# A change to a kernel

A Trainium2 kernel in raw Bass. Each change is traced through the code before it is run; then its result is given, and at the end why.

## The inputs

The reference program's inputs, by name, type and shape:

~~~text
L0_attn_x: float32 [4, 2048, 256]
L0_attn_qkv_w: float32 [256, 768]
L0_attn_qkv_b: float32 [768]
L0_attn_out_w: float32 [256, 256]
L0_attn_out_b: float32 [256]
L0_ffn_gate_w: float32 [16, 256]
L0_ffn_gate_bias: float32 [16]
L0_ffn_w1: float32 [16, 192, 256]
L0_ffn_w2: float32 [16, 256, 192]
L0_ffn_w3: float32 [16, 192, 256]
L0_ffn_ws1: float32 [192, 256]
L0_ffn_ws2: float32 [256, 192]
L0_ffn_ws3: float32 [192, 256]
L0_c: float32 [4, 256]
L0_wmod: float32 [256, 1536]
~~~

## The kernel

This version passes the check below. Parts that the changes do not touch are left out, as marked.

~~~python
from contextlib import ExitStack
import numpy as np
import concourse.bass as bass
from concourse import mybir
F32 = mybir.dt.float32
I32 = mybir.dt.int32
U32 = mybir.dt.uint32
BF16 = mybir.dt.bfloat16
ALU = mybir.AluOpType
ACT = mybir.ActivationFunctionType
AX = mybir.AxisListType
B, T, D, H, HD = 4, 2048, 256, 16, 16
N = B * T
NT = N // 128
E, I, G = 16, 192, 4
NE = E + 1
TOPK = 4
PARTS = 2
FIRST = (0, 32)
TILES = (32, 32)
MT = max(TILES)
NI = tuple(n * TOPK + E - 1 for n in TILES)
BIG = 1e30
EPS = 1e-5
class Queues:
    ENGINES = ("sync", "tensor", "vector", "scalar", "gpsimd")
    def __init__(self, nc, ctx):
        self.nc, self.ctx = nc, ctx
        self.q = {e: [] for e in self.ENGINES}
        self.sem, self.count = {}, {}
    def add(self, engine, fn, after=(), mark=None, dma=False):
        if mark is not None:
            if mark not in self.sem:
                self.sem[mark] = self.ctx.enter_context(self.nc.semaphore(mark))
                self.count[mark] = 0
            self.count[mark] += 16 if dma else 1
        flat = [x for t in after if t is not None for x in ([t] if isinstance(t[0], str) else t)]
        self.q[engine].append((fn, tuple(flat), mark, 16 if dma else 1))
        return None if mark is None else (mark, self.count[mark])
    def everything(self):
        return list(self.count.items())
    def pause(self, engine, tokens):
        self.q[engine].append((None, tuple(tokens), None, 0))
    def play(self, engine, eng):
        seen = {}
        for fn, after, mark, inc in self.q[engine]:
            for name, value in after:
                if seen.get(name, 0) < value:
                    eng.wait_ge(self.sem[name], value)
                    seen[name] = value
            if fn is None:
                continue
            ins = fn(eng)
            if mark is not None:
                ins.then_inc(self.sem[mark], inc)
class Arena:
    def __init__(self, nc, start):
        self.nc, self.at, self.n = nc, start, 0
    def __call__(self, name, shape, dt):
        size = int(np.prod(shape[1:])) * (2 if dt == BF16 else 4)
        size = (size + 31) // 32 * 32
        t = self.nc.alloc_sbuf_tensor_at(name, shape, dt, offset=self.at)
        self.at += size
        return t
def program(nc, x, wqk, wv, bqk, bv, wo, ob, gw, gbias, w13, w2, cT, wmod, ropec, ropes, consts, fconst, out):
    def scratch(name, shape, dt=F32):
        return nc.dram_tensor(name, shape, dt, kind="Internal").ap()
# ... lines 68 to 76 left out
    with ExitStack() as ctx:
        Q = Queues(nc, ctx)
        PB = ctx.enter_context(nc.psum_tensor("PB", [128, 8, 512], F32))
        A = Arena(nc, (int(nc.sbuf_base) + 31) // 32 * 32)
# ... lines 81 to 118 left out
        def load(dst, src, mark, after=()):
            return Q.add("sync", lambda e: e.dma_start(dst, src), after=after, mark=mark, dma=True)
# ... lines 121 to 126 left out
        def load_x(c):
            tx[c] = load(xt[:, c % 2], xch[c], f"l_x{c % 2}", [x_free[c % 2]])
# ... lines 129 to 191 left out
        now = {}
        def p_norm(c):
            s = c % 2
            for i in range(4):
                t = Q.add("vector", lambda e, i=i: e.bn_stats(st6[:, s, i, :], xt[:, s, i, :]), after=[tx[c]], mark="ln")
            for i in range(4):
                t = Q.add("vector", lambda e, i=i: e.bn_aggr(mv[:, s, i, :], st6[:, s, i, :]), after=[t], mark="ln")
            t = Q.add("vector", lambda e: e.tensor_scalar(ve[:, s, :], mv[:, s, :, 1], EPS, None, ALU.add), after=[t], mark="ln")
            now["rs", c] = Q.add("gpsimd", lambda e: e.tensor_tensor(rstd[:, s, :], ve[:, s, :], mhalf[:, :], ALU.pow),
                                 after=[t, t_k], mark="rs")
        def p_rows(c):
            s, b = c % 2, c // 4
            for i in range(4):
# ... lines 205 to 221 left out
        def p_qkv(c):
            s, b, tok = c % 2, c // 4, (c % 4) * 512
            th = now["hT", c]
            for z in (0, 1):
                tq = []
                for m in (2 * z, 2 * z + 1):
                    for f in (0, 1):
                        t = Q.add("tensor", lambda e, m=m, f=f: e.matmul(
                            PB[:, 2 + m, :], wqk_s[:, f, 128 * m:128 * m + 128], hT[:, s, f, :], start=f == 0, stop=f == 1),
                            after=[th, t_w, qk_free[m], t_gate], mark="qk")
                    tq.append(t)
                lo, hi = 2 + 2 * z, 3 + 2 * z
                C, S = rC[:, tok:tok + 512], rS[:, tok:tok + 512]
                def rot(dst, bank, tab):
                    return lambda e: e.scalar_tensor_tensor(out=dst, in0=PB[:, bank, :], scalar=bqk_s[:, bank - 2:bank - 1],
                                                            in1=tab, op0=ALU.add, op1=ALU.mult)
                for half, (tl, th_, op) in enumerate(((C, S, ALU.subtract), (S, C, ALU.add))):
                    Q.add("vector", rot(ta[:, half], lo, tl), after=[tq[0], ro[half]], mark="rot")
                    t = Q.add("vector", rot(tb[:, half], hi, th_), after=[tq[1]], mark="rot")
                    ro[half] = Q.add("gpsimd", lambda e, half=half, z=z, op=op: e.tensor_tensor(
                        r[:, s, 2 * z + half, :], ta[:, half], tb[:, half], op), after=[t, r_free[s]], mark="rsum")
                qk_free[2 * z] = qk_free[2 * z + 1] = t
# ... lines 244 to 259 left out
            now["r", c] = ro[1]
        def p_hi(c):
            s = c % 2
            t = Q.add("scalar", lambda e: e.activation(pt[:, s, 0], r[:, s], ACT.Copy), after=[now["r", c], pt_free[s]], mark="p_hi")
            r_free[s] = now["rest", c] = Q.add("gpsimd", lambda e: e.tensor_tensor(pe_[:, s], r[:, s], pt[:, s, 0], ALU.subtract),
                                               after=[t, pe_free[s]], mark="p_rest")
        def p_lo(c):
            s, b, tok = c % 2, c // 4, (c % 4) * 512
            t = Q.add("scalar", lambda e: e.activation(pt[:, s, 1], pe_[:, s], ACT.Copy), after=[now["rest", c]], mark="p_mid")
            t = pe_free[s] = Q.add("vector", lambda e: e.tensor_tensor(pt[:, s, 2], pe_[:, s], pt[:, s, 1], ALU.subtract),
                                   after=[t], mark="p_lo")
            for z in (0, 1):
                for k in range(3):
                    for half in (0, 1):
                        dst = parts_d[b, :, z, k, 8 * half:8 * half + 8, tok:tok + 512]
                        pt_free[s] = Q.add("sync", lambda e, k=k, z=z, half=half, dst=dst: e.dma_start(
                            dst, pt[:, s, k, 2 * z + half, :]), after=[t], mark=f"w_p{s}", dma=True)
        stages = (p_norm, p_rows, p_qkv, p_hi, p_lo)
        for it in range(16 + len(stages) - 1):
            for d in reversed(range(len(stages))):
                if 0 <= it - d < 16:
                    stages[d](it - d)
        done_p = Q.everything()
        A.at = phase_start
        L = A("L", [128, NT, 16], F32)
        sidu = A("sidu", [128, NT, 4], U32)
        wts = A("wts", [128, NT, 4], F32)
        tile_e = [A(f"tile_e{p}", [1, NI[p] + 1], I32) for p in range(PARTS)]
        gw_s = A("gw_s", [128, 2, 16], F32)
        gbB = A("gbB", [128, 16], F32)
        FC = MT + NI[0] + 1 + 1 + 2 * E
        fc_s = A("fc_s", [128, FC], F32)
        osb = A("osb", [128, 2, 512], F32)
        d16 = A("d16", [128, 2, 16], F32)
        r16 = A("r16", [128, 2, 16], F32)
        rden = A("rden", [128, 2, 512], F32)
        mx = A("mx", [128, 4, 16, 4], F32)
        nm = A("nm", [128, 4, 16], F32)
        nh = A("nh", [16, 2, 2, 128], BF16)
        XI = 5
# ... lines 300 to 302 left out
        lT = A("lT", [128, 2, 128], F32)
# ... lines 304 to 309 left out
        R = {n: A(n, [128, MT, 16], F32) for n in ("sg", "sb_", "rk", "cm", "sa")}
        R["selb"] = A("selb", [128, MT, 16], BF16)
        R["wsum"] = A("wsum", [128, MT], F32)
        R.update({n: A(n, [128, 16], F32) for n in ("cnt", "ntile", "zidx", "zpad")})
        R["cend"] = A("cend", [128, 2, 16], F32)
        R["zidu"] = A("zidu", [128, PARTS, 16], U32)
        R["utri"] = A("utri", [128, 128], BF16)
        R["onesb"] = A("onesb", [128, 128], BF16)
        on_at = A.at
        ON = A("ON", [128, 4, T], F32)
        qo_at = A.at
        QO = A("QO", [98, 3, 4, T], BF16)
        ko_at = A.at
        KO = A("KO", [98, 3, 4, T], BF16)
        v_at = A.at
        V = A("V", [128, 2, 16, 68], F32)
        NP = 5
        P = A("P", [128, NP, 2, 512], F32)
        for e in Q.ENGINES:
            Q.pause(e, done_p)
        t_mx = Q.add("vector", lambda e: e.memset(mx[:, :, :, :], -3.0e38), mark="a_mx")
        t_ones = Q.add("gpsimd", lambda e: e.memset(KO[96:98, :, :, :], 1.0), mark="a_ones")
        t_o0 = Q.add("vector", lambda e: e.memset(PB[:, 7, :], 0.0), mark="a_o0")
        Q.pause("vector", [t_mx, t_o0])
        def load_g(g, after):
            b, h0, s = g // 4, 4 * (g % 4), (g + 2) % 3
            for dst, z, plan in ((QO, 0, ((0, 0, 3), (48, 0, 2), (80, 0, 1))),
                                 (KO, 1, ((0, 0, 1), (16, 0, 1), (32, 0, 1), (48, 1, 1), (64, 1, 1), (80, 2, 1)))):
                for row, k, n in plan:
                    t = load(dst[row:row + 16 * n, s], parts_d[b, h0:h0 + 4, z, k:k + n].rearrange("h k d t -> (k d) h t"), f"l_g{s}", after)
            return t
        def load_v(g, after):
            return load(V[:, g % 2], v_d[g // 4, g % 4], f"l_v{g % 2}", after)
        units = [0]
        unit_read = []
        unit_banks = [4, 5, 6]
        bank7 = [None]
        def unit_bank():
            u = units[0]
            units[0] += 1
            if len(unit_banks) == 1:
                return 7, bank7[0] if bank7[0] is not None else unit_read[u - 1]
            n = len(unit_banks)
            return unit_banks[u % n], unit_read[u - n] if u >= n else None
        def unit_done(t):
            unit_read.append(t)
            if len(unit_banks) == 1:
                bank7[0] = None
        nm_dma = {}
        loaded = {}
        loaded_v = {}
        def max_units(g):
            s = (g + 2) % 3
            for j in range(4):
                for t in range(16):
                    n_all = 128 * (t + 1)
                    for kc in range((n_all + 511) // 512):
                        def emit(j=j, t=t, kc=kc, n=min(512, n_all - 512 * kc), last=512 * kc + 512 >= n_all):
                            bank, free = unit_bank()
                            tk = Q.add("tensor", lambda e: e.matmul(
                                PB[:, bank, 0:n], QO[0:96, s, j, 128 * t:128 * t + 128],
                                KO[0:96, s, j, 512 * kc:512 * kc + n], start=True, stop=True),
                                after=[loaded[g], free], mark="s")
                            if last:
                                tk = Q.add("tensor", lambda e: e.matmul(
                                    PB[:, bank, n - 128:n], identb[:, :], m1[:, :], start=False, stop=True,
                                    skip_group_check=True), mark="s")
                            unit_done(Q.add("vector", lambda e: e.tensor_reduce(
                                mx[:, j, t, kc:kc + 1], PB[:, bank, 0:n], AX.X, ALU.max), after=[tk], mark="mx"))
                        yield emit
                def fin(j=j):
                    now["nm"] = Q.add("vector", lambda e: e.tensor_reduce(nm[:, j, :], mx[:, j], AX.X, ALU.max, negate=True),
                                      after=[unit_read[-1]], mark="nm")
                yield fin
                def turn(j=j):
                    bank, free = unit_bank()
                    tk = Q.add("tensor", lambda e: e.transpose(PB[0:16, bank, 0:128], nm[:, j, :], ident[:, :]),
                               after=[now["nm"], free], mark="s")
                    tk = Q.add("vector", lambda e: e.tensor_copy(nh[:, j % 2, 0, :], PB[0:16, bank, 0:128]),
                               after=[tk, nm_dma.get((g, j - 2) if j > 1 else (g - 1, j + 2))], mark="nh")
                    tk = Q.add("vector", lambda e: e.tensor_tensor(nh[:, j % 2, 1, :], PB[0:16, bank, 0:128], nh[:, j % 2, 0, :],
                                                                   ALU.subtract), after=[tk], mark="mx")
                    unit_done(tk)
                    for k in (0, 1):
                        nm_dma[g, j] = Q.add("gpsimd", lambda e, k=k: e.dma_start(
                            QO[96 + k:97 + k, s, j, :].rearrange("o (t q) -> o t q", q=128),
                            nh[:, j % 2, k, :]), after=[tk, loaded[g]], mark=f"w_nm{j}", dma=True)
                yield turn
        on_tok = {}
        proj_tok = {}
        xin_free = [None] * XI
# ... lines 401 to 405 left out
        x1_tok, h2_tok, l_tok = {}, {}, {}
        t_rt = load(gw_s[:, :, :], gw.rearrange("(k p) n -> p k n", p=128), "l_rt")
        t_rt = load(fc_s[:, :], fconst, "l_rt")
        t_rt = load(gbB[:, :], gbias.partition_broadcast(128), "l_rt")
        def o_load(b, t):
            i = 16 * b + t
            if t == 0:
                now["ga", b] = load(gaB[:, :], mod_d[0, b].partition_broadcast(128), "l_ga", [gaB_free[0]])
                now["mod", b] = load(modB[:, :, :], mod_d[2:4, b].partition_broadcast(128), "l_mb", [modB_free[0]])
            now["xi", i] = load(xin[:, i % XI], x[128 * i:128 * i + 128, :], f"l_xi{i % XI}", [xin_free[i % XI]])
        def o_proj(b, t):
            i = 16 * b + t
            bank, free = unit_bank()
            for gi in range(4):
                tk = Q.add("tensor", lambda e, gi=gi: e.matmul(
                    PB[:, bank, 0:256], ON[:, gi, 128 * t:128 * t + 128], wo_s[:, gi, :], start=gi == 0, stop=gi == 3),
                    after=[free, on_tok[b, 3, t // 4]], mark="s")
            proj_tok[b, t] = tk
            now["xo", i] = Q.add("vector", lambda e: e.tensor_tensor(xo[:, i % 2], PB[:, bank, 0:256], obB[:, :], ALU.add),
                                 after=[tk, xo_free[i % 2]], mark="xo")
            unit_done(now["xo", i])
        def o_x1(b, t):
            i = 16 * b + t
            tk = Q.add("gpsimd", lambda e: e.tensor_tensor(xo[:, i % 2], xo[:, i % 2], gaB[:, :], ALU.mult),
                       after=[now["xo", i], now["ga", b]], mark="xg")
            gaB_free[0] = tk
            tk = Q.add("gpsimd", lambda e: e.tensor_tensor(xin[:, i % XI], xo[:, i % 2], xin[:, i % XI], ALU.add),
                       after=[tk, now["xi", i]], mark="x1")
            xo_free[i % 2] = now["x1", i] = tk
            x1_tok[i] = Q.add("sync", lambda e: e.dma_start(x1_d[128 * i:128 * i + 128, :], xin[:, i % XI]), after=[tk],
                              mark=f"w_x1{i % XI}", dma=True)
        def o_stat(b, t):
            i = 16 * b + t
            k = i % 2
            tk = Q.add("vector", lambda e: e.bn_stats(st6f[:, k], xin[:, i % XI]), after=[now["x1", i]], mark="ln2")
            tk = Q.add("vector", lambda e: e.bn_aggr(mvf[:, k], st6f[:, k]), after=[tk, now.get(("xn2", i - 2))], mark="ln2")
            tk = Q.add("vector", lambda e: e.tensor_scalar(vef[:, k:k + 1], mvf[:, k, 1:2], EPS, None, ALU.add), after=[tk, now.get(("rs2", i - 2))], mark="ln2")
            now["rs2", i] = Q.add("gpsimd", lambda e: e.tensor_tensor(rsf[:, k:k + 1], vef[:, k:k + 1], mhalf[:, 0:1], ALU.pow),
                                  after=[tk, now.get(("xn2", i - 2))], mark="rs2")
        def o_h2(b, t):
            i = 16 * b + t
            k, k3 = i % 2, i % 3
            tk = Q.add("vector", lambda e: e.tensor_scalar(
                h2t[:, k3], xin[:, i % XI], mvf[:, k, 0:1], rsf[:, k:k + 1], ALU.subtract, ALU.mult),
                after=[now["rs2", i], h2_free[k3]], mark="xn2")
            now["xn2", i] = tk
            xin_free[i % XI] = (tk, x1_tok[i])
            tk = Q.add("gpsimd", lambda e: e.tensor_tensor(h2t[:, k3], h2t[:, k3], modB[:, 1], ALU.mult), after=[tk, now["mod", b]], mark="md2")
            tk = Q.add("gpsimd", lambda e: e.tensor_tensor(h2t[:, k3], h2t[:, k3], modB[:, 0], ALU.add), after=[tk], mark="md2")
            modB_free[0] = now["h2", i] = tk
            h2_tok[i] = Q.add("sync", lambda e: e.dma_start(h2_d[128 * i:128 * i + 128, :], h2t[:, k3]), after=[tk],
                              mark=f"w_h2{k3}", dma=True)
        def o_turn(b, t):
            i = 16 * b + t
            bank, free = unit_bank()
            for f in (0, 1):
                tk = Q.add("tensor", lambda e, f=f: e.transpose(
                    PB[:, bank, 128 * f:128 * f + 128], h2t[:, i % 3, 128 * f:128 * f + 128], ident[:, :]),
                    after=[now["h2", i], free], mark="s")
            h2_free[i % 3] = (tk, h2_tok[i])
            now["lT", i] = Q.add("scalar", lambda e: e.activation(
                lT[:, :, :], PB[:, bank, 0:256].rearrange("p (f q) -> p f q", f=2), ACT.Copy), after=[tk, lT_free[0]], mark="lT")
            unit_done(now["lT", i])
        def o_logits(b, t):
            i = 16 * b + t
            bank, free = unit_bank()
            for f in (0, 1):
                tk = Q.add("tensor", lambda e, f=f: e.matmul(PB[:, bank, 0:16], lT[:, f, :], gw_s[:, f, :],
                                                             start=f == 0, stop=f == 1), after=[now["lT", i], t_rt, free], mark="s")
            lT_free[0] = tk
            l_tok[i] = Q.add("vector", lambda e: e.tensor_copy(L[:, i, :], PB[:, bank, 0:16]), after=[tk], mark="L")
            unit_done(l_tok[i])
        o_stages = (o_load, o_proj, o_x1, o_stat, o_h2, o_turn, o_logits)
        def project(b):
            for it in range(16 + len(o_stages) - 1):
                for d in reversed(range(len(o_stages))):
                    if 0 <= it - d < 16 and o_stages[d] is not None:
                        o_stages[d](b, it - d)
                        yield
        st_read = [None, None]
        p_read = [None] * NP
        np_ = [0]
        o_free = [t_o0]
        osb_free = [None, None]
        d16_free = [None, None]
        r16_free = [None, None]
        rd_free = [None, None]
        nchunk = [0]
        done_g = {}
        pend = []
        late = []
        def tick(n=1):
            for _ in range(n):
                for x_ in list(late):
                    x_[0] -= 1
                    if x_[0] <= 0:
                        late.remove(x_)
                        x_[1]()
        def st_one(g, p, c, kt, jj, pb):
            s, j = (g + 2) % 3, 2 * p + jj
            q0 = max(c * 512, kt * 128)
            n = (c + 1) * 512 - q0
            diag = kt >= 4 * c
# ... lines 509 to 515 left out
            if diag:
                te = Q.add("gpsimd", lambda e: e.affine_select(
                    out=P[:, pb, :, 0:128], in_=P[:, pb, :, 0:128], compare_op=ALU.is_ge, fill=0.0, base=0,
                    pattern=[[0, 2], [1, 128]], channel_multiplier=-1), after=[te], mark="cut")
            return pb, te, q0 - c * 512, n
        def pv(g, c, kt, pair):
# ... lines 522 to 524 left out
            for j in range(4):
                pb, te, o0, n = pair[j // 2]
                tk = Q.add("tensor", lambda e, j=j, pb=pb, o0=o0, n=n: e.matmul(
                    PB[32 * j:32 * j + 17, 7, o0:512], V[:, g % 2, kt, 17 * j:17 * j + 17], P[:, pb, j % 2, 0:n],
                    start=kt == 0, stop=True, skip_group_check=True),
                    after=[pair[0][1], pair[1][1], loaded_v[g], o_free[0] if kt == 0 else None], mark="pv")
            for pb, *_ in pair:
                p_read[pb] = tk
# ... lines 533 to 538 left out
            def invert():
                t2 = d16_free[ob_] = Q.add("vector", lambda e: e.reciprocal(r16[:, ob_, :], d16[:, ob_, :]),
                                           after=[t1, r16_free[ob_]], mark="rd")
                t3 = r16_free[ob_] = Q.add("sync", lambda e: e.dma_start(
                    rd_d[ch].rearrange("j (a f) -> (j a) f", f=16), r16[:, ob_, :]), after=[t2], mark=f"w_rd{ob_}", dma=True)
                for j in range(4):
                    t4 = load(rden[32 * j:32 * j + 32, ob_, :], rd_d[ch, j].partition_broadcast(32), f"l_rd{ob_}", [t3, rd_free[ob_]])
                now["rd", ch] = t4
            def norm():
                need = [proj_tok[b - 1, 4 * c + i] for i in range(4)] if b > 0 else []
                ton = Q.add("gpsimd", lambda e: e.tensor_tensor(
                    ON[:, gi, 512 * c:512 * c + 512], osb[:, ob_], rden[:, ob_], ALU.mult), after=[now["rd", ch], toc, *need], mark="on")
                osb_free[ob_] = rd_free[ob_] = ton
                on_tok[b, gi, c] = ton
            late.append([4, invert])
            late.append([8, norm])
            return tk
        def group(g, pump):
            mu = list(max_units(g + 1)) if g < 15 else []
            done = [0]
            def unit(limit):
                if done[0] < min(limit, len(mu)):
                    mu[done[0]]()
                    done[0] += 1
            for i, (c, kt) in enumerate([(c, kt) for c in range(4) for kt in range(4 * c + 4)]):
                want = min(len(mu), -(-len(mu) * (i + 1) // 38))
                pbs = [(np_[0] + k) % NP for k in (0, 1)]
                np_[0] += 2
                st_one(g, 0, c, kt, 0, pbs[0])
                unit(want)
                p0 = st_one(g, 0, c, kt, 1, pbs[0])
                unit(want)
                if len(pend) == 2:
                    g_, *rest = pend.pop(0)
                    done_g[g_] = pv(g_, *rest)
                unit(want)
                st_one(g, 1, c, kt, 0, pbs[1])
                unit(want)
                p1 = st_one(g, 1, c, kt, 1, pbs[1])
                while done[0] < want:
                    unit(want)
                pend.append((g, c, kt, (p0, p1)))
                if i >= 2:
                    for x_ in pump:
                        x_[1] += x_[2]
                        while x_[1] >= 1:
                            x_[1] -= 1
                            next(x_[0], None)
                tick()
                if i == 9 and 0 < g and g + 2 < 16:
                    loaded[g + 2] = load_g(g + 2, [done_g[g - 1]])
                if i == 9 and g < 15:
                    loaded_v[g + 1] = load_v(g + 1, [done_g[g - 1]] if g > 0 else [])
                if g == 15 and 9 <= i < 9 + 3 * len(w_parts) and i % 3 == 0:
                    load_w13(w_parts[(i - 9) // 3])
        for g in range(3):
# ... lines 595 to 600 left out
        def load_w13(part):
            lo, hi = part
            for f in (0, 1):
                t_ew["w13"] = load(W13[f][:, lo:hi], w13[f, :, lo:hi], "l_ew", [done_g[14]])
# ... lines 605 to 608 left out
        hs_free = [None] * 3
        flat = {n: R[n][:, :, :].rearrange("p t e -> p (t e)") for n in ("sg", "rk", "sa")}
        hs = [flat["sg"][:, 0:256], flat["sg"][:, 256:512], flat["rk"][:, 0:256]]
        zr = flat["sa"][:, 0:256]
        hs_n = [0]
        def route(p):
            T0, PT = FIRST[p], TILES[p]
            sg, sb_, rk, cm, sa, selb = (R[n][:, 0:PT, :] for n in ("sg", "sb_", "rk", "cm", "sa", "selb"))
            gs, gt, gr, slot = sa[:, :, 0:4], sa[:, :, 4:8], sa[:, :, 8:12], sg
            wsum = R["wsum"][:, 0:PT]
            cnt, ntile, zidx, zpad = (R[n][:, :] for n in ("cnt", "ntile", "zidx", "zpad"))
            cend = R["cend"]
            n_i = NI[p] + 1
            tie, tic = (cm.rearrange("p t e -> p (t e)")[0:1, n_i * k:n_i * k + n_i] for k in (0, 1))
            k128, tix = fc_s[:, 0:PT], fc_s[0:1, MT:MT + n_i]
            o = MT + NI[0] + 1
            iotas, spare = fc_s[:, o:o + 1], fc_s[:, o + 1 + E * p:o + 1 + E * p + E]
            if p == 0:
                t_on = Q.add("gpsimd", lambda e: e.memset(R["onesb"][:, :], 1.0), mark="f_o")
                ready["ut"] = Q.add("gpsimd", lambda e: e.affine_select(
                    out=R["utri"][:, :], in_=R["onesb"][:, :], compare_op=ALU.is_gt, fill=0.0, base=0, pattern=[[1, 128]],
                    channel_multiplier=-1), after=[t_on], mark="f_u")
            last = [(l_tok[T0 + PT - 1], *([*ready["slots", p - 1], ready["z", p - 1], t_tail[p - 1]] if p else []))]
            def vec(fn, *more):
                last[0] = Q.add("vector", fn, after=[last[0], *more], mark="rt")
            last[0] = Q.add("scalar", lambda e: e.activation(sg, L[:, T0:T0 + PT, :], ACT.Exp, scale=-1.0),
                            after=[last[0]], mark="sge")
            vec(lambda e: e.tensor_scalar(rk, sg, 1.0, None, ALU.add))
            vec(lambda e: e.reciprocal(sg, rk))
            yield
            vec(lambda e: e.tensor_tensor(sb_, sg, gbB[:, :].unsqueeze(1).broadcast_to([128, PT, 16]), ALU.add), t_rt)
            m4 = sb_.rearrange("p t (g m) -> p t g m", m=4)
            first = True
            for a in range(4):
                for c in range(a + 1, 4):
                    vec(lambda e, a=a, c=c, d=gs if first else gt: e.tensor_tensor(d, m4[:, :, :, a], m4[:, :, :, c], ALU.add))
                    if not first:
                        vec(lambda e: e.tensor_tensor(gs, gs, gt, ALU.max))
                    first = False
                    yield
            vec(lambda e: e.memset(gr, 0.0))
            vec(lambda e: e.memset(rk, 0.0))
            def ranks(vals, rank, tmp, n):
                for d in range(1, n):
                    lo, hi = vals[:, :, 0:n - d], vals[:, :, d:n]
                    vec(lambda e, lo=lo, hi=hi, d=d: e.tensor_tensor(tmp[:, :, 0:n - d], lo, hi, ALU.is_ge))
                    vec(lambda e, d=d: e.tensor_tensor(rank[:, :, d:n], rank[:, :, d:n], tmp[:, :, 0:n - d], ALU.add))
                    vec(lambda e, d=d: e.scalar_tensor_tensor(
                        out=rank[:, :, 0:n - d], in0=rank[:, :, 0:n - d], scalar=1.0, in1=tmp[:, :, 0:n - d],
                        op0=ALU.add, op1=ALU.subtract))
                    yield
            yield from ranks(gs, gr, gt, 4)
            vec(lambda e: e.tensor_scalar(gr, gr, 2.0, None, ALU.is_lt))
            vec(lambda e: e.tensor_scalar(gt, gr, -1.0, BIG, ALU.add, ALU.mult))
            vec(lambda e: e.tensor_tensor(m4, m4, gr.unsqueeze(3).broadcast_to([128, PT, 4, 4]), ALU.mult))
            vec(lambda e: e.tensor_tensor(m4, m4, gt.unsqueeze(3).broadcast_to([128, PT, 4, 4]), ALU.add))
            yield
            yield from ranks(sb_, rk, cm, 16)
            vec(lambda e: e.tensor_scalar(selb, rk, 4.0, None, ALU.is_lt))
            t_sel = last[0]
            vec(lambda e: e.tensor_tensor(cm, selb, sg, ALU.mult))
            vec(lambda e: e.tensor_reduce(wsum, cm, AX.X, ALU.add))
            vec(lambda e: e.tensor_scalar(wsum, wsum, 1e-20, None, ALU.add))
            vec(lambda e: e.reciprocal(wsum, wsum))
            vec(lambda e: e.tensor_tensor(cm, cm, wsum.unsqueeze(2).broadcast_to([128, PT, 16]), ALU.mult))
            vec(lambda e: e.tensor_scalar(cm, cm, 2.5, None, ALU.mult))
            yield
            for lo in range(0, PT, 32):
                n = min(32, PT - lo)
                for mat, dst in ((R["onesb"], sa), (R["utri"], slot)):
                    bank, free = unit_bank()
                    tk = Q.add("tensor", lambda e, lo=lo, n=n, mat=mat, bank=bank: e.matmul(
                        PB[:, bank, 0:16 * n], mat[:, :], selb[:, lo:lo + n, :].rearrange("p t e -> p (t e)"), start=True, stop=True),
                        after=[t_sel, ready["ut"], free], mark="s")
                    vec(lambda e, lo=lo, n=n, dst=dst, bank=bank: e.tensor_copy(
                        dst[:, lo:lo + n, :], PB[:, bank, 0:16 * n].rearrange("p (t e) -> p t e", e=16)), tk)
                    unit_done(last[0])
                    yield
            vec(lambda e: e.tensor_tensor(slot, slot, sa, ALU.subtract))
            bufs = [sa, sb_]
            d = 1
            while d < PT:
                a_, b_ = bufs
                vec(lambda e, a_=a_, b_=b_, d=d: e.tensor_copy(b_[:, 0:d, :], a_[:, 0:d, :]))
                vec(lambda e, a_=a_, b_=b_, d=d: e.tensor_tensor(b_[:, d:PT, :], a_[:, d:PT, :], a_[:, 0:PT - d, :], ALU.add))
                bufs = [b_, a_]
                d *= 2
                yield
            inc, other = bufs
            vec(lambda e: e.tensor_tensor(slot, slot, inc, ALU.add))
            vec(lambda e: e.tensor_copy(cnt, inc[:, PT - 1, :]))
            ticmp = other.rearrange("p t e -> p (t e)").rearrange("p (e t) -> p e t", e=16)
            vec(lambda e: e.tensor_tensor(ticmp, cnt.unsqueeze(2).broadcast_to([128, 16, PT]),
                                          k128.unsqueeze(1).broadcast_to([128, 16, PT]), ALU.is_gt), t_rt)
            vec(lambda e: e.tensor_reduce(ntile, ticmp, AX.X, ALU.add))
            yield
            vec(lambda e: e.tensor_copy(cend[:, 0, :], ntile))
            cur, d = 0, 1
            while d < 16:
                vec(lambda e, cur=cur, d=d: e.tensor_copy(cend[:, 1 - cur, 0:d], cend[:, cur, 0:d]))
                vec(lambda e, cur=cur, d=d: e.tensor_tensor(cend[:, 1 - cur, d:16], cend[:, cur, d:16], cend[:, cur, 0:16 - d], ALU.add))
                cur, d = 1 - cur, 2 * d
            ce_, base = cend[:, cur, :], cend[:, 1 - cur, :]
            vec(lambda e: e.tensor_tensor(base, ce_, ntile, ALU.subtract))
            vec(lambda e: e.tensor_scalar(base, base, 128.0, None, ALU.mult))
            yield
            vec(lambda e: e.tensor_tensor(slot, slot, base.unsqueeze(1).broadcast_to([128, PT, 16]), ALU.add))
            vec(lambda e: e.tensor_tensor(zidx, base, cnt, ALU.add))
            vec(lambda e: e.scalar_tensor_tensor(out=zidx, in0=zidx, scalar=iotas, in1=spare, op0=ALU.add, op1=ALU.subtract))
            vec(lambda e: e.scalar_tensor_tensor(out=zpad, in0=ntile, scalar=128.0, in1=cnt, op0=ALU.mult, op1=ALU.subtract))
            vec(lambda e: e.tensor_scalar(zpad, zpad, iotas, None, ALU.is_gt))
            vec(lambda e: e.tensor_tensor(zidx, zidx, zpad, ALU.mult))
            vec(lambda e: e.tensor_tensor(R["zidu"][:, p, :], zidx, spare, ALU.add))
            ready["zi", p] = last[0]
            yield
            sidx = other.rearrange("p t e -> p (t e)")[:, 0:4 * PT].rearrange("p (t j) -> p t j", j=4)
            for j in range(TOPK):
                for src, dst in ((slot, sidx[:, :, j]), (cm, wts[:, T0:T0 + PT, j])):
                    vec(lambda e, src=src, j=j: e.scalar_tensor_tensor(
                        out=inc, in0=rk, scalar=float(j), in1=src, op0=ALU.is_equal, op1=ALU.mult))
                    vec(lambda e, dst=dst: e.tensor_reduce(dst, inc, AX.X, ALU.add))
                yield
            vec(lambda e: e.tensor_copy(sidu[:, T0:T0 + PT, :], sidx))
            ready["idx", p] = last[0]
            vec(lambda e: e.memset(tie, 0.0))
            for z in range(E):
                vec(lambda e, z=z: e.tensor_scalar(tic, tix, ce_[0:1, z:z + 1], None, ALU.is_ge))
                vec(lambda e: e.tensor_tensor(tie, tie, tic, ALU.add))
                if z % 3 == 2:
                    yield
            vec(lambda e: e.tensor_copy(tile_e[p][:, :], tie))
            ready["rt", p] = last[0]
            yield
        def scatter(p):
            ends = {}
            rows = {}
            t_z = Q.add("gpsimd", lambda e: e.memset(zr, 0.0), after=[ready["rt", p]], mark="f_z")
            for z in range(TILES[p] * TOPK, NI[p] + 1):
                t_tail[p] = Q.add("sync", lambda e, z=z: e.dma_start(xg_d[p][128 * z:128 * z + 128, :], zr),
                                  after=[t_z], mark=f"w_t{p}", dma=True)
            yield
            def fetch(t_):
                i, k = FIRST[p] + t_, (hs_n[0] + t_) % 3
                rows[t_] = load(hs[k], h2_d[128 * i:128 * i + 128, :], f"l_hs{k}", [h2_tok[i], hs_free[k], ready["rt", p]])
            fetch(0)
            fetch(1)
            for z in range(E):
                ready["z", p] = Q.add("gpsimd", lambda e, z=z: e.indirect_dma_start(
                    xg_d[p][:, :], bass.IndirectOffsetOnAxis(R["zidu"][:, p, z:z + 1], 0), zr, None),
                    after=[ready["zi", p], t_tail[p], t_z], mark=f"w_z{p}", dma=True)
                yield
            for t_ in range(TILES[p]):
                i, k = FIRST[p] + t_, (hs_n[0] + t_) % 3
                for j in range(TOPK):
                    ends[k] = hs_free[k] = Q.add("gpsimd", lambda e, i=i, j=j, k=k: e.indirect_dma_start(
                        xg_d[p][:, :], bass.IndirectOffsetOnAxis(sidu[:, i, j:j + 1], 0), hs[k], None),
                        after=[ready["idx", p], ready["z", p], rows[t_]], mark=f"w_s{p}{k}", dma=True)
                    yield
                if t_ + 2 < TILES[p]:
                    fetch(t_ + 2)
            hs_n[0] += TILES[p]
            ready["slots", p] = tuple(ends.values())
        def chain(*gens):
            for f in gens:
                yield from f
        def drain(f):
            for _ in f:
                pass
        part0 = chain(route(0), scatter(0))
        for g in range(16):
            pump = []
            if g % 4 == 0 and g > 0:
                pump.append([project(g // 4 - 1), 0.0, 6])
            if 9 <= g <= 14 and g != 12:
                pump.append([part0, 0.0, 0.6 if g < 11 else 1.6])
            group(g, pump)
            if g % 4 == 0 and g > 0:
                drain(pump[0][0])
        drain(part0)
        for x_ in pend:
            t_end = pv(*x_)
            tick()
        while late:
            tick()
        A.at = qo_at + NE * 2 * I * 4
        W2 = [A("W20", [128, NE, 256], F32)]
        GB = A("GB", [128, 4, 256], F32)
        assert A.at <= ko_at
        A.at = ko_at + NE * 2 * I * 4
        W2.append(A("W21", [128, NE, 256], F32))
        xT = A("xT", [128, 2, 2, 128], F32)
        yo = A("yo", [128, 2, 256], F32)
# ... lines 801 to 806 left out
        XS = 6
# ... lines 808 to 823 left out
        ha_free = [None] * 2
        ht_free = [tuple(unit_read[-3:])] * 2
        haT_free = [t_end] * 2
        y_free = [tuple(unit_read[-3:])]
        yo_free = [None] * 2
        xs_free = [t_end] * XS
        written = {}
        regs = {}
        def job_load(n, job):
            kind, p, i = job
            src, after = (xg_d[p], [ready["slots", p]]) if kind == "x" else (h2_d, [h2_tok[i]])
            if kind == "s":
                now["xs", i] = load(xs[:, n % XS], x1_d[128 * i:128 * i + 128, :], f"l_x1{n % XS}", [x1_tok[i], xs_free[n % XS]])
            return load(xq[:, n % 3], src[128 * i:128 * i + 128, :], f"l_q{n % 3}", [*after, xq_free[n % 3]])
        def job_in(n, job, tl):
            k = n % 2
            for f in (0, 1):
                t = Q.add("tensor", lambda e, f=f: e.transpose(PB[:, k, 128 * f:128 * f + 128], xq[:, n % 3, 128 * f:128 * f + 128], ident[:, :]),
                          after=[tl, xT_psum[k]], mark="jt")
            xq_free[n % 3] = t
            t = Q.add("scalar", lambda e: e.activation(xT[:, k], PB[:, k, 0:256].rearrange("p (f q) -> p f q", f=2), ACT.Copy),
                      after=[t, xT_free[k]], mark="xT")
            xT_psum[k] = t
            return t
        RB = 8
        def expert_of(job, eng):
            kind, p, i = job
            if kind != "x":
                return None
            if (p, i) not in regs:
                n = min(RB, NI[p] + 1 - i)
                half = i // RB % 2 * RB
                eng.load(pe_regs[half:half + n], tile_e[p][0:1, i:i + n])
                for j in range(n):
                    regs[p, i + j] = eng.snap(pe_regs[half + j], min_val=0, max_val=E)
            return regs[p, i]
# ... lines 860 to 865 left out
                def mm(e, f=f):
                    ex = expert_of(job, e)
                    w = W13[f][:, E, :] if ex is None else W13[f][:, bass.ds(ex, 1), :]
                    return e.matmul(PB[:, 2 + k, 0:2 * I], xT[:, k, f, :], w, start=f == 0, stop=f == 1)
# ... lines 870 to 876 left out
        def job_turn(n, job, th):
            k = n % 2
            Q.add("tensor", lambda e: e.transpose(PB[:, 4 + k, 0:128], ha[:, k, 0:128], ident[:, :]), after=[th, ht_free[k]], mark="ht")
            t = Q.add("tensor", lambda e: e.transpose(PB[0:64, 4 + k, 128:256], ha[:, k, 128:192], ident[:, :]), mark="ht")
            ha_free[k] = t
            Q.add("scalar", lambda e: e.activation(haT[:, k, 0, :], PB[:, 4 + k, 0:128], ACT.Copy), after=[t, haT_free[k]], mark="haT")
            t = Q.add("scalar", lambda e: e.activation(haT[0:64, k, 1, :], PB[0:64, 4 + k, 128:256], ACT.Copy), mark="haT")
            ht_free[k] = t
            return t
# ... lines 886 to 888 left out
            def mm(e, half):
                ex = expert_of(job, e)
                rows = slice(0, 128) if half == 0 else slice(0, 64)
                w = W2[half][rows, E, :] if ex is None else W2[half][rows, bass.ds(ex, 1), :]
                return e.matmul(PB[:, 6, 0:256], haT[rows, k, half, :], w, start=half == 0, stop=half == 1)
# ... lines 894 to 912 left out
        yg_free = [t_end] * 2
        def collect(p):
            wy = [written["y", p, k] for k in (0, 1)]
            if p == 0:
                wy += [proj_tok[3, t_] for t_ in range(16)]
            rows = {}
            def fetch(t_):
                i, k = FIRST[p] + t_, t_ % 2
                for j in range(TOPK):
                    rows[t_] = Q.add("gpsimd", lambda e, j=j: e.indirect_dma_start(
                        yg[:, k, j, :], None, y_d[p][:, :], bass.IndirectOffsetOnAxis(sidu[:, i, j:j + 1], 0)),
                        after=[*wy, ready["idx", p], yg_free[k]], mark=f"l_yg{k}", dma=True)
            fetch(0)
            for t_ in range(TILES[p]):
                i, k = FIRST[p] + t_, t_ % 2
                if t_ + 1 < TILES[p]:
                    fetch(t_ + 1)
                yield
                used = None
                if p > 0:
                    while ("used", t_) not in now:
                        yield
                    used = now["used", t_]
                t = Q.add("vector", lambda e, t_=t_, i=i, k=k: e.tensor_scalar(
                    acc[:, t_, :], yg[:, k, 0, :], wts[:, i, 0:1], None, ALU.mult), after=[rows[t_], used, ready["idx", p]], mark="cb")
                for j in range(1, TOPK):
                    t = Q.add("vector", lambda e, t_=t_, i=i, k=k, j=j: e.scalar_tensor_tensor(
                        out=acc[:, t_, :], in0=yg[:, k, j, :], scalar=wts[:, i, j:j + 1], in1=acc[:, t_, :], op0=ALU.mult, op1=ALU.add),
                        after=[t], mark="cb")
                yg_free[k] = now["acc", i] = t
        lag = []
        count = [0]
        def run(jobs, *pumps):
            pumps = [[f, 0.0, rate] for f, rate in pumps]
            n0 = count[0]
            rows = {}
            def ahead(m):
                if m < len(jobs):
                    rows[m] = job_load(n0 + m, jobs[m])
            ahead(0)
            ahead(1)
            for m, job in enumerate([*jobs, None, None, None]):
                if job is not None:
                    n = count[0]
                    count[0] += 1
                    lag.append([n, job, 0, None, rows.get(m)])
                for x_ in list(lag):
                    n, jb, st_, tk, tl = x_
                    if st_ == 0:
                        x_[3] = job_in(n, jb, tl)
                        ahead(m + 2)
                    elif st_ == 1:
                        x_[3] = job_gate(n, jb, tk)
                    elif st_ == 2:
                        x_[3] = job_turn(n, jb, tk)
                    else:
                        job_down(n, jb, tk, tl)
                        lag.remove(x_)
                    x_[2] += 1
                for f in pumps:
                    f[1] += f[2]
                    while f[1] >= 1:
                        f[1] -= 1
                        next(f[0], None)
            for f in pumps:
                drain(f[0])
        routed = [[("x", p, i) for i in range(NI[p])] for p in range(PARTS)]
        run(routed[0], (chain(project(3), route(1), scatter(1)), 3))
        run(routed[1], (collect(0), 0.25))
        run([("s", p, FIRST[p] + i) for p in range(PARTS) for i in range(TILES[p])], (collect(1), 0.6))
        Q.pause("sync", [(k, v) for k, v in Q.everything() if k.startswith("w_")])
        block = ctx.enter_context(nc.Block())
        @block.sync
        def _(eng):
            Q.play("sync", eng)
        @block.tensor
        def _(eng):
            pe_regs.extend(eng.alloc_register(f"expert{j}") for j in range(2 * RB))
            Q.play("tensor", eng)
        @block.vector
        def _(eng):
            Q.play("vector", eng)
        @block.scalar
        def _(eng):
            Q.play("scalar", eng)
        @block.gpsimd
        def _(eng):
            Q.play("gpsimd", eng)
def tables():
    inv = (1.0 / (np.float32(10000.0) ** (np.arange(0, HD, 2, dtype=np.float32) / np.float32(HD)))).astype(np.float32)
# ... lines 1003 to 1013 left out
    fcon[:, MT + n] = k
    for p in range(PARTS):
        fcon[:, MT + 1 + n + E * p:MT + 1 + n + E * p + E] = (NI[p] + 1 + np.arange(E)[None, :]) * 128 + k[:, None]
    return np.ascontiguousarray(np.tile(c, (16, 1))), np.ascontiguousarray(np.tile(s, (16, 1))), cons, fcon
def kernel(L0_attn_x, L0_attn_qkv_w, L0_attn_qkv_b, L0_attn_out_w, L0_attn_out_b, L0_ffn_gate_w, L0_ffn_gate_bias,
# ... lines 1019 to 1052 left out
    args = {n: nc.dram_tensor(f"in_{n}", v.shape, mybir.dt.from_np(v.dtype), kind="ExternalInput").ap()
            for n, v in arrays.items()}
    args["out"] = nc.dram_tensor("out_0", (N, D), F32, kind="ExternalOutput").ap()
# ... lines 1056 to 1059 left out
~~~

## The check

Each version is built for the chip and then run in the instruction-level simulator with its race detector on. The run must end, and the outputs must be finite and agree with the reference within bounds. A version can fail by a data race, a semaphore race, a deadlock, NaN or inf, wrong values, a read of memory that it has not written, or a refusal by the build. The simulator fills memory that was never written with NaN and refuses most reads of bytes that still belong to an earlier tile.

## Change 1, to the kernel above

~~~diff
--- before.py
+++ after.py
@@ -274,11 +274,11 @@
                         dst = parts_d[b, :, z, k, 8 * half:8 * half + 8, tok:tok + 512]
                         pt_free[s] = Q.add("sync", lambda e, k=k, z=z, half=half, dst=dst: e.dma_start(
                             dst, pt[:, s, k, 2 * z + half, :]), after=[t], mark=f"w_p{s}", dma=True)
-        stages = (p_norm, p_rows, p_qkv, p_hi, p_lo)
-        for it in range(16 + len(stages) - 1):
-            for d in reversed(range(len(stages))):
+        stages = ((p_rows, 1), (p_qkv, 2), (p_lo, 4), (p_hi, 3), (p_norm, 0))
+        for it in range(16 + 4):
+            for stage, d in stages:
                 if 0 <= it - d < 16:
-                    stages[d](it - d)
+                    stage(it - d)
         done_p = Q.everything()
         A.at = phase_start
         L = A("L", [128, NT, 16], F32)
@@ -479,7 +479,9 @@
         def project(b):
             for it in range(16 + len(o_stages) - 1):
                 for d in reversed(range(len(o_stages))):
-                    if 0 <= it - d < 16 and o_stages[d] is not None:
+                    if 0 <= it - d < 16:
+                        while o_stages[d] is o_proj and (b, 3, (it - d) // 4) not in on_tok:
+                            yield
                         o_stages[d](b, it - d)
                         yield
         st_read = [None, None]
@@ -631,28 +633,30 @@
             last = [(l_tok[T0 + PT - 1], *([*ready["slots", p - 1], ready["z", p - 1], t_tail[p - 1]] if p else []))]
             def vec(fn, *more):
                 last[0] = Q.add("vector", fn, after=[last[0], *more], mark="rt")
+            def any_(fn, *more):
+                last[0] = Q.add("gpsimd" if p == 0 else "vector", fn, after=[last[0], *more], mark="rg" if p == 0 else "rt")
             last[0] = Q.add("scalar", lambda e: e.activation(sg, L[:, T0:T0 + PT, :], ACT.Exp, scale=-1.0),
                             after=[last[0]], mark="sge")
             vec(lambda e: e.tensor_scalar(rk, sg, 1.0, None, ALU.add))
             vec(lambda e: e.reciprocal(sg, rk))
             yield
-            vec(lambda e: e.tensor_tensor(sb_, sg, gbB[:, :].unsqueeze(1).broadcast_to([128, PT, 16]), ALU.add), t_rt)
+            any_(lambda e: e.tensor_tensor(sb_, sg, gbB[:, :].unsqueeze(1).broadcast_to([128, PT, 16]), ALU.add), t_rt)
             m4 = sb_.rearrange("p t (g m) -> p t g m", m=4)
             first = True
             for a in range(4):
                 for c in range(a + 1, 4):
-                    vec(lambda e, a=a, c=c, d=gs if first else gt: e.tensor_tensor(d, m4[:, :, :, a], m4[:, :, :, c], ALU.add))
+                    any_(lambda e, a=a, c=c, d=gs if first else gt: e.tensor_tensor(d, m4[:, :, :, a], m4[:, :, :, c], ALU.add))
                     if not first:
                         vec(lambda e: e.tensor_tensor(gs, gs, gt, ALU.max))
                     first = False
                     yield
-            vec(lambda e: e.memset(gr, 0.0))
-            vec(lambda e: e.memset(rk, 0.0))
+            any_(lambda e: e.memset(gr, 0.0))
+            any_(lambda e: e.memset(rk, 0.0))
             def ranks(vals, rank, tmp, n):
                 for d in range(1, n):
                     lo, hi = vals[:, :, 0:n - d], vals[:, :, d:n]
                     vec(lambda e, lo=lo, hi=hi, d=d: e.tensor_tensor(tmp[:, :, 0:n - d], lo, hi, ALU.is_ge))
-                    vec(lambda e, d=d: e.tensor_tensor(rank[:, :, d:n], rank[:, :, d:n], tmp[:, :, 0:n - d], ALU.add))
+                    any_(lambda e, d=d: e.tensor_tensor(rank[:, :, d:n], rank[:, :, d:n], tmp[:, :, 0:n - d], ALU.add))
                     vec(lambda e, d=d: e.scalar_tensor_tensor(
                         out=rank[:, :, 0:n - d], in0=rank[:, :, 0:n - d], scalar=1.0, in1=tmp[:, :, 0:n - d],
                         op0=ALU.add, op1=ALU.subtract))
@@ -660,8 +664,8 @@
             yield from ranks(gs, gr, gt, 4)
             vec(lambda e: e.tensor_scalar(gr, gr, 2.0, None, ALU.is_lt))
             vec(lambda e: e.tensor_scalar(gt, gr, -1.0, BIG, ALU.add, ALU.mult))
-            vec(lambda e: e.tensor_tensor(m4, m4, gr.unsqueeze(3).broadcast_to([128, PT, 4, 4]), ALU.mult))
-            vec(lambda e: e.tensor_tensor(m4, m4, gt.unsqueeze(3).broadcast_to([128, PT, 4, 4]), ALU.add))
+            any_(lambda e: e.tensor_tensor(m4, m4, gr.unsqueeze(3).broadcast_to([128, PT, 4, 4]), ALU.mult))
+            any_(lambda e: e.tensor_tensor(m4, m4, gt.unsqueeze(3).broadcast_to([128, PT, 4, 4]), ALU.add))
             yield
             yield from ranks(sb_, rk, cm, 16)
             vec(lambda e: e.tensor_scalar(selb, rk, 4.0, None, ALU.is_lt))
@@ -670,7 +674,7 @@
             vec(lambda e: e.tensor_reduce(wsum, cm, AX.X, ALU.add))
             vec(lambda e: e.tensor_scalar(wsum, wsum, 1e-20, None, ALU.add))
             vec(lambda e: e.reciprocal(wsum, wsum))
-            vec(lambda e: e.tensor_tensor(cm, cm, wsum.unsqueeze(2).broadcast_to([128, PT, 16]), ALU.mult))
+            any_(lambda e: e.tensor_tensor(cm, cm, wsum.unsqueeze(2).broadcast_to([128, PT, 16]), ALU.mult))
             vec(lambda e: e.tensor_scalar(cm, cm, 2.5, None, ALU.mult))
             yield
             for lo in range(0, PT, 32):
@@ -684,18 +688,18 @@
                         dst[:, lo:lo + n, :], PB[:, bank, 0:16 * n].rearrange("p (t e) -> p t e", e=16)), tk)
                     unit_done(last[0])
                     yield
-            vec(lambda e: e.tensor_tensor(slot, slot, sa, ALU.subtract))
+            any_(lambda e: e.tensor_tensor(slot, slot, sa, ALU.subtract))
             bufs = [sa, sb_]
             d = 1
             while d < PT:
                 a_, b_ = bufs
                 vec(lambda e, a_=a_, b_=b_, d=d: e.tensor_copy(b_[:, 0:d, :], a_[:, 0:d, :]))
-                vec(lambda e, a_=a_, b_=b_, d=d: e.tensor_tensor(b_[:, d:PT, :], a_[:, d:PT, :], a_[:, 0:PT - d, :], ALU.add))
+                any_(lambda e, a_=a_, b_=b_, d=d: e.tensor_tensor(b_[:, d:PT, :], a_[:, d:PT, :], a_[:, 0:PT - d, :], ALU.add))
                 bufs = [b_, a_]
                 d *= 2
                 yield
             inc, other = bufs
-            vec(lambda e: e.tensor_tensor(slot, slot, inc, ALU.add))
+            any_(lambda e: e.tensor_tensor(slot, slot, inc, ALU.add))
             vec(lambda e: e.tensor_copy(cnt, inc[:, PT - 1, :]))
             ticmp = other.rearrange("p t e -> p (t e)").rearrange("p (e t) -> p e t", e=16)
             vec(lambda e: e.tensor_tensor(ticmp, cnt.unsqueeze(2).broadcast_to([128, 16, PT]),
@@ -730,7 +734,7 @@
                 yield
             vec(lambda e: e.tensor_copy(sidu[:, T0:T0 + PT, :], sidx))
             ready["idx", p] = last[0]
-            vec(lambda e: e.memset(tie, 0.0))
+            any_(lambda e: e.memset(tie, 0.0))
             for z in range(E):
                 vec(lambda e, z=z: e.tensor_scalar(tic, tix, ce_[0:1, z:z + 1], None, ALU.is_ge))
                 vec(lambda e: e.tensor_tensor(tie, tie, tic, ALU.add))
@@ -775,12 +779,15 @@
             for _ in f:
                 pass
         part0 = chain(route(0), scatter(0))
+        proj = [project(b) for b in range(4)]
         for g in range(16):
             pump = []
             if g % 4 == 0 and g > 0:
-                pump.append([project(g // 4 - 1), 0.0, 6])
-            if 9 <= g <= 14 and g != 12:
-                pump.append([part0, 0.0, 0.6 if g < 11 else 1.6])
+                pump.append([proj[g // 4 - 1], 0.0, 4])
+            if g % 4 == 3:
+                pump.append([proj[g // 4], -8.0, 2])
+            if 9 <= g <= 14:
+                pump.append([part0, 0.0, 0.6 if g < 11 else 1.2])
             group(g, pump)
             if g % 4 == 0 and g > 0:
                 drain(pump[0][0])
@@ -977,9 +984,9 @@
             for f in pumps:
                 drain(f[0])
         routed = [[("x", p, i) for i in range(NI[p])] for p in range(PARTS)]
-        run(routed[0], (chain(project(3), route(1), scatter(1)), 3))
+        run(routed[0], (chain(proj[3], route(1), scatter(1)), 3))
         run(routed[1], (collect(0), 0.25))
-        run([("s", p, FIRST[p] + i) for p in range(PARTS) for i in range(TILES[p])], (collect(1), 0.6))
+        run([("s", p, FIRST[p] + i) for p in range(PARTS) for i in range(TILES[p])], (collect(1), 0.5))
         Q.pause("sync", [(k, v) for k, v in Q.everything() if k.startswith("w_")])
         block = ctx.enter_context(nc.Block())
         @block.sync
~~~

### Trace

1. Hunks in order.
   - Phase P stages are emitted as rows(it-1), qkv(it-2), lo(it-4), hi(it-3), norm(it-0). Touches hT, r, pt, pe_ and PSUM banks 2 to 5.
   - `project` can now yield while `on_tok[b, 3, chunk]` is absent.
   - `route` sends some operations through `any_`: gpsimd with mark `rg` for part 0, vector with mark `rt` for part 1. Touches sb_, gs, gt, gr, rk, cm, slot, the scan buffers and tie.
   - The pumps change. `proj[g//4]` starts at g = 3, 7, 11, 15 with credit -8 and rate 2, and continues at g = 4, 8, 12 with rate 4. part0 is also pumped in g = 12, at rate 1.2 from g = 11. Touches the unit banks 4, 5, 6 and `unit_read`.
   - Part 1 uses `proj[3]`, and collect(1) drops to rate 0.5.

2. Phase P. Does any stage now read a token before it is made?
   - At it=5, rows(4) comes before qkv(3). qkv(3) needs `now["hT", 3]`, made at it=4.
   - hi(2) needs `pt_free[0]` and `pe_free[0]` from lo(0), emitted at it=4. `now["r", 2]` comes from qkv(2) at it=4.
   - lo(1) reads `now["rest", 1]`, made at it=4.
   - qkv(3) waits on `r_free[1]` from hi(1), also it=4.
   - norm(5) still follows rows(4), as before.
   - At it=19 only lo(15) runs.
   - The hT release and the row tiles lie in lines left out. On the printed lines every producer still precedes its consumer.

3. `any_` operands. gpsimd gets tensor_tensor and memset on SBUF tiles only. The two copies out of `PB` remain `vec`, so no PSUM operand reaches gpsimd. ALU.add, mult and subtract on F32 are elementwise. The two-operation `tensor_scalar` calls stay on vector.

4. `any_` ordering. Each call waits on `last[0]` and replaces it, so the chain alternates between `rt` and `rg`, one wait per step. For `ranks`: vector writes tmp (`rt` n), gpsimd adds into rank (`rg` m, waits n), vector updates rank (waits m). Each semaphore is raised by a single engine, so a value names one operation. `tie` is cleared by gpsimd and then read by vector through the chain. Nothing is open here.

5. Deadlock. Every token names an operation already emitted, and each queue plays in emission order, so no cycle can form among engines. Could the new `while ... yield` spin for ever under a drain? proj[0] is drained after g=4, by which time `on_tok[0, 3, 3]` is set (step 7). For proj[3], `while late: tick()` sets the last tokens before `run`. The loops end.

6. `fin` takes `after=[unit_read[-1]]`, and assumes that the latest unit covers the last `mx` reduction of its j. Can a pump come between?
   - Per j there are 4*(1+2+3+4) = 40 emits, one fin and one turn: 42 items, 168 in all.
   - `want` is ceil(168*(i+1)/38).
   - At i=8 it is ceil(39.79) = 40, so the last emit of j=0 is done and fin (index 40) falls in i=9.
   - At i=27 it is ceil(123.79) = 124. Items 84 to 123 are the emits of j=2, and fin is index 124, in i=28.
   - For j=1 and j=3, fin is index 82 and 166. `want` goes 80, 84 and 164, 168, so no pump comes between.
   - The pump runs after `while done[0] < want`, so it does separate emit and fin at i=8 and i=27.

7. Pump progress in g=3. Credit goes -6, -4, -2, 0, 2 for i = 2 to 6, so there are two steps per iteration from i=6.
   - The first step is load(0). The generator then stalls at o_proj(0).
   - Chunk 0 ends at i=3 and its pv is popped at i=5. The `late` entry of 8 expires at the tick of i=12, after that pump, so o_proj(0) runs at i=13. Nothing touches `unit_read` at i=8.
   - Chunk 1 ends at i=11, is popped at i=13, and norm runs at the tick of i=20. Chunk 3 ends at i=39, is popped at i=1 of g=4, and its norm runs at i=8.

8. Steps from i=13 (O load, P proj, X x1, S stat, H h2, T turn, L logits):
   - 13: P0 O1; 14: X0 P1; 15: O2 S0; 16: X1 P2; 17: O3 H0
   - 18: S1 X2; 19: P3 O4; 20: T0 H1; 21: S2 X3; 22: P4 O5
   - 23: L0 T1; 24: H2 S3; 25: X4 P5; 26: O6 L1; 27: T2 H3

   P4 needs chunk 1, available from the pump of i=21. So at i=27, between the last emit of j=2 and its fin, the pump issues o_turn(2) and o_h2(3).

9. What does fin then wait on? o_turn ends with `unit_done(now["lT", i])`, a scalar-engine token. fin becomes `nm[:, 2, :]` from `mx[:, 2]`, waiting only on `lT`.
   - Does lT imply the last reduction? Its transposes wait on `now["h2", 2]` and on `free = unit_read[u-3]`. The last reduction (t=15, kc=3) is unit u-1 and kc=2 is u-2. Only kc=1 is covered.
   - The activation's other wait, `lT_free`, is the logits matmul L1 from i=26, issued before these emits.
   - The tensor engine issued the score matmul before the transposes, which says nothing about the vector reduction reading the score.

10. Could the vector queue supply the order through another wait? Between the reduction and fin it holds only the xn2 of o_h2(3).
    - That waits on `rs2` for i=3, from o_stat at i=24, and on `h2_free[0]`, the T0 transposes and the h2 store. All of these predate the i=27 emits.
    - o_stat, whose bn_aggr waits on its own bn_stats and so would prove earlier vector work complete, is not in this window.
    - st_one at the head of i=28 is partly left out; its visible vector involvement is none.

    `mx[:, 2, 15, 2:4]` is written and then read on vector with no semaphore between. The Trainium skill's VectorE page states that the DRAIN does not make a same-engine read after write safe and that a semaphore is needed. One intervening operation was measured to remove the staleness, but that is no wait a race detector can count.

11. Did the old schedule avoid this? In g=4 at rate 6 the pump at i=8 ran steps 37 to 42: T H S X P O. The last unit was P, whose `xo` token is a vector operation after the reduction. By i=27 the 16 tiles were exhausted. The old pump therefore never left an `lT` token uncovered there; the new rate 2 does, in g=3 and by the same arithmetic again in g=7.

12. Remaining places. In g=9 to 14 the route units end with vector tokens (`unit_done(last[0])` after `vec`), so fin stays covered by those. l_tok[31] exists before route(0) starts, since proj[1] is drained at g=8. ON reuse is guarded by `need` from `proj_tok[b-1, ...]`, complete after the drain in the group g%4==0, and the norm callbacks of chunk c there read tokens for tiles 4c to 4c+3. The first such callback, chunk 0 of g=4, is at i=12. By then g=3 and the rate 4 pump have emitted those tiles.

13. Weighing. The one fault found is the missing order between the last `mx` reductions of j=2 and the `nm` reduction, first in g=3 at i=27/28. It is fixed by emission order, not by timing. Simulated values may still be right, so the race detector is expected to speak first. The residual doubt is whether the detector accepts order within the vector queue. The forecast is a data race on `mx`.

Verdict before the run: it fails with a data race (chance of passing: 13 in 100).

### Result

The version failed with a data race.

~~~text
RaceCondition: Single-core race (core 0)
READ(mx_98) without proper synchronization with prior op WRITE(mx_98) which is DVE instruction #1292, but this READ is only synchronized with DVE instructions through #1291.
Prior Instruction I-30490 : DVE TensorReduce wait:S[s]>=1112 out=[dt.float32@mx_98_set+190:[[256, 128], [1, 1]]] in=[dt.float32@PB_set+2048:[[4096, 128], [1, 512]]] op=AluOpType.max axis=AxisListType.X  update:S[mx]++1
Current Instruction I-30497 : DVE TensorReduce wait:S[lT]>=3 out=[dt.float32@nm_99_set+32:[[64, 128], [1, 16]]] in=[dt.float32@mx_98_set+128:[[256, 128], [4, 16], [1, 4]]] op=AluOpType.max axis=AxisListType.X negate=True  update:S[nm]++1
~~~

## Trying a fix

Steps 9 and 10 found this. `S[lT]>=3` is tile 2's activation; `nm_99_set+32` is j=2, and `mx_98_set+190` is t=15, kc=2, DVE #1292, one past #1291. `fin` must wait on its own reductions' token, whatever unit a pump inserts.

~~~diff
--- before.py
+++ after.py
@@ -375,10 +375,11 @@
                                     PB[:, bank, n - 128:n], identb[:, :], m1[:, :], start=False, stop=True,
                                     skip_group_check=True), mark="s")
-                            unit_done(Q.add("vector", lambda e: e.tensor_reduce(
-                                mx[:, j, t, kc:kc + 1], PB[:, bank, 0:n], AX.X, ALU.max), after=[tk], mark="mx"))
+                            now["mx"] = Q.add("vector", lambda e: e.tensor_reduce(
+                                mx[:, j, t, kc:kc + 1], PB[:, bank, 0:n], AX.X, ALU.max), after=[tk], mark="mx")
+                            unit_done(now["mx"])
                         yield emit
                 def fin(j=j):
                     now["nm"] = Q.add("vector", lambda e: e.tensor_reduce(nm[:, j, :], mx[:, j], AX.X, ALU.max, negate=True),
-                                      after=[unit_read[-1]], mark="nm")
+                                      after=[now["mx"]], mark="nm")
                 yield fin
                 def turn(j=j):
~~~

The mark `mx` is raised by vector alone, so waiting on the last reduction's count covers every earlier reduction of that j, including kc=2 and kc=3. No count, bank or buffer changes, and the token always precedes `fin`, so no deadlock arises. The risk is a second fault after group 3: part 0 on gpsimd, or `proj[3]` beginning in g=15 beside left-out set-up lines. The printed waits there look complete, so a pass is likelier. Chance of passing: 77 in 100.

The patched version passed the check.

The pass bears out the cause: neither feared second fault appeared, in part 0 on gpsimd or with `proj[3]` beginning in g=15. The patched version was not run on a chip. The patch cures the fault; it makes `fin` wait on its own last `mx` reduction for every j and group, drops a wait on an unrelated unit, and gives up no part of the change. By the printed lines no other place needs mending.

## Why change 1 failed

A read after write within the vector engine needs a wait or an explicit drain between the two: the message shows this pair without proper synchronization, and the Trainium skill's VectorE page states that the per-op DRAIN does not make it safe. Before the change, the unit preceding a separated `fin` was the last reduction itself or a later vector operation, such as o_proj's `xo`. Harm on a chip is unclear: that page measured that one intervening DVE op removes the staleness, and o_h2(3)'s `xn2` stands between by emission order; it gives no guarantee.

The trace in hindsight. The forecast was right, for the right cause; steps 8, 9 and 10 decided it. Step 12 is false in "In g=9 to 14 the route units end with vector tokens (...), so fin stays covered by those". In g=11 `proj[2]` has the same credit and rate and issues its T at i=27, while part0 emitted its two matmul units in g=10 (yields 28 and 29, against 44 by the end of g=10). The last unit there is again `lT` (not run alone; the patched version covers it too). Step 11's list of g=3 and g=7 therefore misses g=11. The failing run settles the doubt in step 13: the detector does not accept queue order alone between a vector write and a later vector read. Step 10 leaned on the partly unseen st_one. Step 4 is inexact in "the chain alternates between `rt` and `rg`, one wait per step": consecutive calls can stay on one engine, as the two memsets do, and some take a second wait, such as `t_rt`; the order that it concludes holds.

To carry over. When a change re-times generators that share a "last token" such as `unit_read[-1]`, check at each point where a pump can fall between the last write and its reader whose token that is and which earlier work it covers.
